# A change to a kernel

A Trainium2 kernel in raw Bass. Each change is traced through the code before it is run; then its result is given, and at the end why.

## The inputs

From the reference program:

~~~python
kernel_name = 'mk_decoder_preln_d1_seqx_r4_34af18'
~~~

The reference program's inputs, by name, type and shape:

~~~text
x: float32 [4, 512, 512]
ctx_1024: float32 [4, 512, 256]
L0_attn_Wq: float32 [512, 512]
L0_attn_bq: float32 [512]
L0_attn_Wk: float32 [512, 64]
L0_attn_bk: float32 [64]
L0_attn_Wv: float32 [512, 64]
L0_attn_bv: float32 [64]
L0_attn_Wo: float32 [512, 512]
L0_attn_bo: float32 [512]
L0_xattn_in_proj_w: float32 [512, 256]
L0_xattn_conv_w: float32 [512, 1, 4]
L0_xattn_conv_b: float32 [512]
L0_xattn_x_proj_w: float32 [48, 512]
L0_xattn_dt_proj_w: float32 [512, 16]
L0_xattn_dt_proj_b: float32 [512]
L0_xattn_A_log: float32 [512, 16]
L0_xattn_D: float32 [512]
L0_ffn_router_weight: float32 [16, 512]
L0_ffn_e_bias: float32 [16]
L0_ffn_w_up: float32 [16, 512, 256]
L0_ffn_w_down: float32 [16, 256, 512]
L0_ffn_shared_up: float32 [512, 1024]
L0_ffn_shared_down: float32 [1024, 512]
~~~

## The kernel

This version passes the check below. Parts that the changes do not touch are left out, as marked.

~~~python
import concourse.bass as bass
from concourse import mybir
from contextlib import ExitStack
F32 = mybir.dt.float32
BF16 = mybir.dt.bfloat16
I32 = mybir.dt.int32
U32 = mybir.dt.uint32
ALU = mybir.AluOpType
ACT = mybir.ActivationFunctionType
AX = mybir.AxisListType
P = 128
B, T, D = 4, 512, 512
DC = 256
H, KV, DH = 16, 2, 32
N, R, TAPS = 16, 16, 4
NT = T // P
KD = D // P
KC = DC // P
STEPS = B * H
HPK = H // KV
# ... lines 21 to 26 stand in the diff
SLOTS = SLOT_TILES * P
def settle(eng, sem):
    eng.sem_inc(sem, 1)
class Track:
    def __init__(self, nc, ctx, name, names, credit=0):
        self.sem = ctx.enter_context(nc.semaphore(name))
        self.index = {n: k for k, n in enumerate(names)}
        self.n, self.credit, self.next = len(names), credit, 0
    def start(self, eng):
        if self.credit:
            eng.sem_inc(self.sem, self.credit * self.n)
    def done(self, instruction, name):
        assert self.index[name] == self.next % self.n, (name, self.next % self.n)
        self.next += 1
        instruction.then_inc(self.sem, 1)
    def wait(self, eng, it, name):
        eng.wait_ge(self.sem, (it + self.credit) * self.n + self.index[name] + 1)
def project(nc, d, keep):
    ctx = ExitStack()
    with ctx:
        def sb(name, shape, dt=F32):
            return ctx.enter_context(nc.sbuf_tensor(name, shape, dt))
        ident = keep["ident"]
        wq = sb("wq", [P, KD, D])
        wk = sb("wk", [P, KD, KV * DH])
        wv = sb("wv", [P, KD, KV * DH])
        w_in = sb("w_in", [P, KC, D])
        w_x = sb("w_x", [P, KD, R + 2 * N])
        w_dt = sb("w_dt", [R, D])
        bq = sb("bq", [P, KD])
        bk = sb("bk", [KV * DH, 1])
        bv = sb("bv", [P, KV * DH])
        conv_w = sb("conv_w", [P, KD, TAPS])
        conv_b = sb("conv_b", [P, KD])
        dt_b = sb("dt_b", [P, KD])
        skip_d = sb("skip_d", [P, KD])
        a_log = sb("a_log", [P, KD, N])
        eps = sb("eps", [P, 1])
        def work(n):
            return keep["attn"][:, n, :].rearrange("p (k t) -> p k t", k=KD)
        xt = work(0)
        x_n_t = work(1)
# ... lines 69 to 75 stand in the diff
        u = work(3)
        ex = sb("ex", [P, KD, T])
        ln = sb("ln", [P, KD, T])
        rows = sb("rows", [R + N, T])
        dt_low = rows[0:R, :]
        k_stage = ln[0:KV * DH, 0, :]
        w1 = xp[:, :, TAPS - 1:]
        du_skip = x_n_t
        bank = [ctx.enter_context(nc.psum_tensor(f"pa{i}", [P, 512], F32)) for i in range(8)]
        s_w = ctx.enter_context(nc.semaphore("a_weights"))
        s_const = ctx.enter_context(nc.semaphore("a_const"))
# ... lines 87 to 93 stand in the diff
        pe_t = Track(nc, ctx, "a_pe", [f"in{j}" for j in four] + [f"xT{k}" for k in four] + [f"q{m}" for m in four]
                     + ["k", "v", "rows", "C"] + [f"Du{l}" for l in four]
                     + [f"dt{j}" for j in four], 1)
        act_t = Track(nc, ctx, "a_act", [f"xp{j}" for j in four] + ["sd"] + [f"xT{k}" for k in four]
                      + [f"q{m}" for m in four] + ["silu", "rows", "C"] + [f"Du{l}" for l in four]
# ... lines 99 to 107 stand in the diff
        @block.sync
        def _(sp):
            def load_batch(b):
                pe_t.wait(sp, b - 1, "xT3")
                sp.dma_start(xt[:, :, :], d["x"][b, :, :].rearrange("(t p) c -> p t c", p=P)).then_inc(s_x, 16)
                pe_t.wait(sp, b - 1, "in3")
# ... lines 114 to 121 stand in the diff
            w(wk[:, :, :], d["wk"].rearrange("(k p) n -> p k n", p=P))
            w(wv[:, :, :], d["wv"].rearrange("(k p) n -> p k n", p=P))
            w(w_x[:, :, :], d["w_x"].rearrange("(k p) n -> p k n", p=P))
            w(w_dt[:, :], d["w_dt"])
            w(bk[:, :], d["bk"].rearrange("(n a) -> n a", a=1))
            w(bv[:, :], d["bv"].rearrange("(a n) -> a n", a=1).broadcast_to([P, KV * DH]))
            w(a_log[:, :, :], d["a_log"].rearrange("(k p) n -> p k n", p=P))
            for out, name in ((bq, "bq"), (conv_b, "conv_b"), (dt_b, "dt_b"), (skip_d, "skip_d")):
# ... lines 130 to 144 stand in the diff
            pool.memset(ident[:, :], 0.0).then_inc(s_const, 1)
            pool.wait_ge(s_const, 1)
            pool.affine_select(out=ident[:, :], in_=ident[:, :], compare_op=ALU.not_equal, fill=1.0, base=0,
# ... lines 148 to 152 left out
            pool.memset(xp[:, :, 0:TAPS - 1], 0.0).then_inc(s_const, 1)
            pool.memset(eps[:, :], EPS).then_inc(s_const, 1)
            pool.wait_ge(s_const, 6)
# ... lines 156 to 161 stand in the diff
                    pool_t.done(pool.tensor_tensor(keep["du"][:, b, j * T:(j + 1) * T], keep["dt"][:, b, j * T:(j + 1) * T],
                                                   u[:, j, :], ALU.mult), f"du{j}")
        @block.tensor
        def _(pe):
# ... lines 166 to 168 left out
            def group(out, pairs):
                for n, (l, r) in enumerate(pairs):
                    last = pe.matmul(out, l, r, start=(n == 0), stop=(n == len(pairs) - 1))
                return last
            with pe.Fori(0, B) as b:
# ... lines 174 to 191 left out
                for m in four:
                    if m < 2:
                        act_t.wait(pe, b - 1, f"Du{m + 2}")
# ... lines 195 to 197 left out
                pe_t.done(group(bank[4][0:KV * DH, :], [(wk[:, k, :], x_n_t[:, k, :]) for k in four]), "k")
# ... lines 199 to 202 left out
                pe_t.done(group(bank[0][0:R + N, :], [(w_x[:, k, 0:R + N], u[:, k, :]) for k in four]), "rows")
                for t in four:
                    last = group(bank[1][:, t * N:(t + 1) * N], [(u[:, k, t * P:(t + 1) * P], w_x[:, k, R + N:]) for k in four])
                pe_t.done(last, "C")
                for l in four:
                    if l < 2:
                        act_t.wait(pe, b, f"q{l + 2}")
                    else:
                        act_t.wait(pe, b, f"Du{l - 2}")
# ... lines 212 to 215 left out
                    pe_t.done(last, f"Du{l}")
# ... lines 217 to 222 left out
        def _(act):
# ... lines 224 to 227 left out
            act.activation(bq[:, :], bq[:, :], ACT.Copy, scale=DH ** -0.5).then_inc(a_log_ready, 1)
            act.wait_ge(a_log_ready, 2)
            with act.Fori(0, B) as b:
                for j in four:
                    pe_t.wait(act, b, f"in{j}")
                    dve_t.wait(act, b - 1, f"rest{j}")
                    act_t.done(act.activation(xp[:, j, TAPS - 1:], bank[j][:, :], ACT.Copy), f"xp{j}")
                dve_t.wait(act, b, "ag3")
                act_t.done(act.activation(rstd[:, :], mean_var[:, :, 1], ACT.Sqrt, bias=eps[:, 0:1]), "sd")
                for k in four:
                    pe_t.wait(act, b, f"xT{k}")
# ... lines 239 to 248 stand in the diff
                dve_t.wait(act, b - 1, "Du3")
                pool_t.wait(act, b - 1, "du3")
                act_t.done(act.activation(u[:, :, :], xc[:, :, :], ACT.Silu), "silu")
                pe_t.wait(act, b, "rows")
                pe_t.wait(act, b - 1, "dt3")
                act.wait_ge(s_b, b * 16 + 16)
                act_t.done(act.activation(rows[:, :], bank[0][0:R + N, :], ACT.Copy), "rows")
                pe_t.wait(act, b, "C")
                act_t.done(act.activation(keep["c_m"][:, b, :].rearrange("p (n t) -> p t n", t=NT),
                                          bank[1][:, 0:NT * N].rearrange("p (t n) -> p t n", t=NT), ACT.Copy), "C")
                for l in four:
                    pe_t.wait(act, b, f"Du{l}")
                    act_t.done(act.activation(keep["acc"][:, b, l * D:(l + 1) * D], bank[6 + l % 2][:, :], ACT.Copy), f"Du{l}")
                for j in four:
                    dve_t.wait(act, b, f"x{j}")
# ... lines 264 to 270 stand in the diff
        @block.vector
        def _(dve):
            dve_t.start(dve)
# ... lines 274 to 276 left out
            for b in range(B):
                dve.tensor_scalar(keep["a_flat"][:, b * N * KD:(b + 1) * N * KD].rearrange("p (n k) -> p k n", k=KD),
                                  a_log[:, :, :], -1.0, None, ALU.mult).then_inc(a_log_ready, 1)
            with dve.Fori(0, B) as b:
# ... lines 281 to 283 left out
                for t in four:
                    dve_t.wait(dve, b, f"st{t}")
                    settle(dve, s_settle)
                    dve_t.done(dve.bn_aggr(mean_var[:, t, :], stats[:, t, :]), f"ag{t}")
                for k in range(TAPS):
                    for j in four:
                        tap = TAPS - 1 - k
                        if k == 0:
# ... lines 292 to 294 left out
                            ins = dve.tensor_scalar(xc[:, j, :], xp[:, j, tap:tap + T], conv_w[:, j, tap:tap + 1],
                                                    conv_b[:, j:j + 1], ALU.mult, ALU.add)
                        else:
                            dve_t.wait(dve, b, f"c{k - 1}{j}")
                            ins = dve.scalar_tensor_tensor(xc[:, j, :], xp[:, j, tap:tap + T], conv_w[:, j, tap:tap + 1],
                                                           xc[:, j, :], ALU.mult, ALU.add)
# ... lines 301 to 304 left out
                for t in four:
                    dve_t.done(dve.tensor_scalar(xt[:, t, :], xt[:, t, :], mean_var[:, t, 0:1], rstd[:, t:t + 1],
                                                 ALU.subtract, ALU.mult), f"xn{t}")
# ... lines 308 to 318 stand in the diff
                for j in four:
                    pe_t.wait(dve, b, f"dt{j}")
                    dve_t.done(dve.tensor_scalar(keep["dt"][:, b, j * T:(j + 1) * T], bank[2 + j % 2][:, :], dt_b[:, j:j + 1],
                                                 None, ALU.add), f"x{j}")
                for j in four:
                    act_t.wait(dve, b, f"exp{j}")
                    dve_t.done(dve.tensor_scalar(w1[:, j, :], ex[:, j, :], 1.0, 1.0, ALU.add, ALU.subtract), f"w1{j}")
                act_t.wait(dve, b, "ln3")
                for j in four:
                    dve_t.wait(dve, b, f"w1{j}")
                    dve_t.done(dve.tensor_tensor(ex[:, j, :], ex[:, j, :], w1[:, j, :], ALU.subtract), f"rest{j}")
                for j in four:
                    dve_t.wait(dve, b, f"rest{j}")
                    dve_t.done(dve.tensor_tensor(ln[:, j, :], ln[:, j, :], ex[:, j, :], ALU.add), f"sum{j}")
                for j in four:
                    dt = keep["dt"][:, b, j * T:(j + 1) * T]
                    dve_t.wait(dve, b, f"sum{j}")
                    dve_t.done(dve.scalar_tensor_tensor(dt, dt, 0.0, ln[:, j, :], ALU.max, ALU.add), f"dt{j}")
def mix(nc, d, keep):
    ctx = ExitStack()
    with ctx:
# ... lines 340 to 348 stand in the diff
        prob_t = [sb(f"prob_t{s}", [P, T]) for s in range(2)]
# ... lines 350 to 355 stand in the diff
        def pb(name):
            return ctx.enter_context(nc.psum_tensor(name, [P, 512], F32))
        sc = [pb(f"sc{i}") for i in range(2)]
        da = [pb(f"da{i}") for i in range(2)]
        yb = [pb(f"yb{i}") for i in range(2)]
        tb = pb("tb")
        ob = pb("ob")
        four = range(4)
# ... lines 364 to 376 stand in the diff
            step(0, 0, (True, False, False))
            step(1, 1, (True, True, False))
            with eng.Fori(2, STEPS - 1, 2) as i:
                step(i, 0, (True, True, True))
                step(i + 1, 1, (True, True, True))
            step(STEPS, 0, (False, True, True))
            step(STEPS + 1, 1, (False, False, True))
        block = ctx.enter_context(nc.Block())
        @block.sync
# ... lines 386 to 394 stand in the diff
            sp.wait_ge(s_zero, 1)
            with sp.Fori(0, SLOT_TILES + 1) as n:
                sp.dma_start(d["sorted_tiles"][n, :, :].rearrange("p (a c) -> p a c", c=P),
                             zero[:, :, :].broadcast_to([P, D // P, P])).then_inc(s_fill, 16)
            sp.wait_ge(s_fill, 16 * (SLOT_TILES + 1))
        @block.gpsimd
# ... lines 401 to 431 stand in the diff
                        act_l.wait(pe, i - 1 if j else i - 2, f"pt{(j - 1) % 4}")
                        for t in range(j + 1):
                            last = pe.transpose(tb[:, t * P:(t + 1) * P], prob[s1][:, off[j] + t * P:off[j] + (t + 1) * P], ident[:, :])
                        pe_l.done(last, f"pt{j}")
# ... lines 436 to 442 stand in the diff
                        act_l.wait(pe, i - 1, f"pt{j}")
                        if j == 0:
                            dve_2.wait(pe, i - 2, "out")
                        for t in range(j + 1):
                            last = pe.matmul(ob[:, s1 * P + j * DH:s1 * P + (j + 1) * DH], prob_t[j % 2][:, t * P:(t + 1) * P],
                                             keep["v"][:, (i - 1) // HPK, t * DH:(t + 1) * DH], start=(t == 0), stop=(t == j))
                        pe_l.done(last, f"pv{j}")
            run(pe, step)
        @block.scalar
        def _(act):
            act_m.start(act)
            act_l.start(act)
            def step(i, s, parts):
                main, lag, _ = parts
                for j in four:
                    if main:
                        dve_m.wait(act, i if j >= 2 else i - 1, f"scan{(j - 2) % 4}")
                        act_m.done(act.activation(da[j % 2][:, :], keep["dt"][:, i // N, j * T:(j + 1) * T], ACT.Exp,
                                                  scale=keep["a_flat"][:, bass.ds(i * KD + j, 1)]), f"a{j}")
                    if lag:
                        pe_l.wait(act, i - 1, f"pt{j}")
                        pe_l.wait(act, i - 1 if j >= 2 else i - 2, f"pv{(j - 2) % 4}")
                        act_l.done(act.activation(prob_t[j % 2][:, 0:(j + 1) * P], tb[:, 0:(j + 1) * P], ACT.Copy), f"pt{j}")
                    if main:
                        dve_m.wait(act, i, f"max{j}")
# ... lines 468 to 473 stand in the diff
            dve_m.start(dve)
            dve_l.start(dve)
            dve_2.start(dve)
            def step(i, s, parts):
                main, lag, last = parts
                if last:
                    pe_l.wait(dve, i - 2, "pv3")
                    dve_2.done(dve.reciprocal(rinv[:, :], row_sum[s][:, :]), "rinv")
                    dve_2.wait(dve, i - 2, "rinv")
                    dve_2.done(dve.tensor_tensor(
                        keep["attn"][:, (i - 2) // H, :].rearrange("p (t h c) -> p t h c", t=NT, h=H)[:, :, (i - 2) % H, :],
                        ob[:, s * P:(s + 1) * P].rearrange("p (t c) -> p t c", t=NT),
                        rinv[:, :].rearrange("p (t a) -> p t a", a=1).broadcast_to([P, NT, DH]), ALU.mult), "out")
                for j in four:
                    if main:
                        pe_m.wait(dve, i, f"qk{j}")
                        act_m.wait(dve, i - 2, f"p{j}")
                        dve_m.done(dve.tensor_reduce(neg_max[s][:, j:j + 1], sc[j % 2][:, 0:(j + 1) * P], AX.X, ALU.max, negate=True), f"max{j}")
# ... lines 492 to 499 stand in the diff
                        dve_l.done(dve.scalar_tensor_tensor(acc, yb[j % 2][:, :], keep["c_flat"][:, bass.ds((i - 1) * NT + j, 1)],
                                                            acc, ALU.mult, ALU.add), f"acc{j}")
            run(dve, step)
def close(nc, d, keep):
    ctx = ExitStack()
    with ctx:
        def sb(name, shape, dt=F32):
            return ctx.enter_context(nc.sbuf_tensor(name, shape, dt))
        ident = keep["ident"]
        FK = FS // P
        wo = sb("wo", [P, KD, D])
        s_up = sb("s_up", [P, KD, FS])
        s_down = sb("s_down", [P, FK, D])
        w_r = sb("w_r", [P, KD, E])
        bo = sb("bo", [P, D])
        eps = sb("eps_c", [P, 1])
        x1 = sb("x1", [P, NT, D])
        z = sb("z", [P, NT, D])
        tr = sb("tr", [P, KD, T])
        h_t = sb("h_t", [P, FK, T])
        attn_b = h_t[:, 0:NT, :]
        stats = sb("stats_c", [P, NT, 6])
        mean_var = sb("mean_var_c", [P, NT, 2])
        rstd = sb("rstd_c", [P, NT])
        relu = [sb(f"relu{s}", [P, T]) for s in range(2)]
        bank = [ctx.enter_context(nc.psum_tensor(f"pc{i}", [P, 512], F32)) for i in range(8)]
        four, eight = range(4), range(FK)
        s_w = ctx.enter_context(nc.semaphore("c_weights"))
        s_eps = ctx.enter_context(nc.semaphore("c_eps"))
        s_settle_dve = ctx.enter_context(nc.semaphore("c_settle_dve"))
        s_settle_pool = ctx.enter_context(nc.semaphore("c_settle_pool"))
        s_x = ctx.enter_context(nc.semaphore("c_x"))
        pe_t = Track(nc, ctx, "c_pe", [f"aT{k}" for k in four] + [f"wo{t}" for t in four] + [f"zT{l}" for l in four]
                     + [f"nT{k}" for k in four] + ["logit"] + [f"up{m}" for m in eight] + [f"down{t}" for t in four], 1)
        act_t = Track(nc, ctx, "c_act", [f"aT{k}" for k in four] + ["sd1", "silu", "sd2"] + [f"nT{k}" for k in four]
                      + [f"relu{m}" for m in eight], 1)
        dve_t = Track(nc, ctx, "c_dve", [f"x1{t}" for t in four]
# ... lines 537 to 540 left out
        pool_t = Track(nc, ctx, "c_pool", ["attn", "xbo", "keep"] + [f"sq{m}" for m in eight], 1)
# ... lines 542 to 574 left out
        def _(pe):
# ... lines 576 to 581 left out
            with pe.Fori(0, B) as b:
                pool_t.wait(pe, b, "attn")
# ... lines 584 to 617 left out
                pool_t.wait(pe, b, f"sq{FK - 1}")
# ... lines 619 to 623 left out
        def _(act):
            act_t.start(act)
            act.wait_ge(s_eps, 1)
            with act.Fori(0, B) as b:
# ... lines 628 to 640 left out
                for m in eight:
                    pe_t.wait(act, b, f"up{m}")
                    pool_t.wait(act, b if m >= 2 else b - 1, f"sq{(m - 2) % FK}")
                    act_t.done(act.activation(relu[m % 2][:, :], bank[6 + m % 2][:, :], ACT.Relu), f"relu{m}")
        @block.vector
        def _(dve):
            dve_t.start(dve)
            dve.wait_ge(s_eps, 1)
            def norm(b, n, src, names):
# ... lines 650 to 661 left out
                if n == 1:
                    pool_t.wait(dve, b - 1, "keep")
# ... lines 664 to 669 left out
            with dve.Fori(0, B) as b:
                pool_t.wait(dve, b, "xbo")
# ... lines 672 to 675 left out
                for l in four:
                    pe_t.wait(dve, b, f"zT{l}")
                    acc = keep["acc"][:, b, l * D:(l + 1) * D]
# ... lines 679 to 681 left out
                    dve_t.done(dve.tensor_tensor(x1[:, l, :], x1[:, l, :], keep["acc"][:, b, l * D:(l + 1) * D], ALU.add), f"x2{l}")
# ... lines 683 to 687 left out
                    dve_t.done(dve.tensor_tensor(keep["acc"][:, b, t * D:(t + 1) * D], bank[4 + t % 2][:, :], x1[:, t, :], ALU.add), f"base{t}")
def experts(nc, d, keep):
    ctx = ExitStack()
    with ctx:
        def sb(name, shape, dt=F32):
            return ctx.enter_context(nc.sbuf_tensor(name, shape, dt))
# ... lines 694 to 717 left out
        bias = sb("bias", [P, E])
        s_w = ctx.enter_context(nc.semaphore("d_weights"))
        s_b = ctx.enter_context(nc.semaphore("d_bias"))
        s_done = ctx.enter_context(nc.semaphore("d_routed"))
        s_sc = ctx.enter_context(nc.semaphore("d_scatter"))
# ... lines 723 to 727 left out
def route(nc, d, keep, ctx, r):
    TT, GS = B * NT, E // GR
    def sb(name, shape, dt=F32):
        return ctx.enter_context(nc.sbuf_tensor(name, shape, dt))
# ... lines 732 to 752 left out
    s_c = ctx.enter_context(nc.semaphore("d_const"))
    s_ch = ctx.enter_context(nc.semaphore("d_chain"))
    s_e = ctx.enter_context(nc.semaphore("d_exp"))
    s_cnt = ctx.enter_context(nc.semaphore("d_count"))
    s_pre = ctx.enter_context(nc.semaphore("d_prefix"))
    block = ctx.enter_context(nc.Block())
    @block.sync
    def _(sp):
        sp.dma_start(r["bias"][:, :], d["e_bias"].rearrange("(a n) -> a n", a=1).broadcast_to([P, E])).then_inc(r["s_b"], 16)
# ... lines 762 to 767 left out
        sp.wait_ge(r["s_b"], 16)
    @block.scalar
    def _(act):
        act.activation(prob, keep["logits"][:, :, :].rearrange("p b (t e) -> p (b t) e", t=NT), ACT.Exp, scale=-1.0).then_inc(s_e, 1)
# ... lines 772 to 797 left out
    def _(dve):
# ... lines 799 to 811 left out
        dve.wait_ge(r["s_b"], 16)
# ... lines 813 to 853 left out
        dve.tensor_tensor(count_bf[:, :].rearrange("p (t e) -> p t e", e=E), hot[0], hot[1], ALU.add).then_inc(s_cnt, 1)
# ... lines 855 to 878 left out
def tiles(nc, d, keep, ctx, r):
    def sb(name, shape, dt=F32):
        return ctx.enter_context(nc.sbuf_tensor(name, shape, dt))
# ... lines 882 to 890 left out
    bank = [ctx.enter_context(nc.psum_tensor(f"pe{i}", [P, 512], F32)) for i in range(8)]
    s_x = [ctx.enter_context(nc.semaphore(f"e_x{s}")) for s in range(2)]
    s_y = [ctx.enter_context(nc.semaphore(f"e_y{s}")) for s in range(2)]
    s_g = [ctx.enter_context(nc.semaphore(f"e_g{s}")) for s in range(2)]
    s_o = ctx.enter_context(nc.semaphore("e_out"))
    pe_m = Track(nc, ctx, "e_pe_main", ["up"], 2)
    pe_x = Track(nc, ctx, "e_pe_x", ["xT"], 2)
    pe_l = Track(nc, ctx, "e_pe_lag", ["hT", "down"], 2)
    act_x = Track(nc, ctx, "e_act_x", ["xT"], 2)
    act_l = Track(nc, ctx, "e_act_lag", ["y"], 2)
    dve_m = Track(nc, ctx, "e_dve_main", ["relu", "sq"], 2)
    dve_l = Track(nc, ctx, "e_dve_lag", ["hT"], 2)
# ... lines 903 to 914 left out
    def _(sp):
# ... lines 916 to 918 left out
        def store(i, s):
            act_l.wait(sp, i, "y")
            sp.dma_start(d["sorted_y_tiles"][i, :, :], y[s]).then_inc(s_y[s], 16)
        for s in range(2):
            sp.sem_inc(s_y[s], 16)
# ... lines 924 to 931 left out
        with sp.Fori(0, B) as b:
            for t in range(NT):
                pair.wait(sp, b * NT + t, "second")
                sp.dma_start(d["out"][b, t * P:(t + 1) * P, :], keep["acc"][:, b, t * D:(t + 1) * D]).then_inc(s_o, 16)
# ... lines 936 to 947 left out
    def _(pe):
# ... lines 949 to 952 left out
        def step(i, s, parts):
            ahead, main, lag = parts
            s1 = 1 - s
            if lag:
                dve_m.wait(pe, i - 1, "sq")
                dve_l.wait(pe, i - 3, "hT")
                for f in range(FK):
                    last = pe.transpose(bank[4 + s1][:, f * P:(f + 1) * P], h[s1][:, f * P:(f + 1) * P], ident[:, :])
                pe_l.done(last, "hT")
            if main:
                e = expert(i)
                act_x.wait(pe, i, "xT")
                dve_m.wait(pe, i - 2, "relu")
                for k in range(KD):
                    last = pe.matmul(bank[2 + s][:, 0:FE], x_t[s][:, k * P:(k + 1) * P], r["w_up"][:, e, k * FE:(k + 1) * FE],
                                     start=(k == 0), stop=(k == KD - 1))
                pe_m.done(last, "up")
            if lag:
                e = expert(i - 1)
                dve_l.wait(pe, i - 1, "hT")
                act_l.wait(pe, i - 3, "y")
                for f in range(FK):
                    last = pe.matmul(bank[6 + s1][:, :], h_t[s1][:, f * P:(f + 1) * P], r["w_down"][:, e, f * D:(f + 1) * D],
                                     start=(f == 0), stop=(f == FK - 1))
                pe_l.done(last, "down")
            if ahead:
                pe.wait_ge(s_x[s1], ((i + 1) // 2) * 16 + 16)
                act_x.wait(pe, i - 1, "xT")
                for k in range(KD):
                    last = pe.transpose(bank[s1][:, k * P:(k + 1) * P], x_in[s1][:, k * P:(k + 1) * P], ident[:, :])
                pe_x.done(last, "xT")
        run(pe, step)
    @block.scalar
    def _(act):
        act_x.start(act)
        act_l.start(act)
        def step(i, s, parts):
            ahead, main, lag = parts
            s1 = 1 - s
            if lag:
                pe_l.wait(act, i - 1, "down")
                act.wait_ge(s_y[s1], (i - 1) // 2 * 16 + 16)
                act_l.done(act.activation(y[s1], bank[6 + s1][:, :], ACT.Copy), "y")
            if ahead:
                pe_x.wait(act, i + 1, "xT")
                pe_m.wait(act, i - 1, "up")
                act_x.done(act.activation(x_t[s1], bank[s1][:, :], ACT.Copy), "xT")
        run(act, step)
    @block.vector
    def _(dve):
# ... lines 1003 to 1005 left out
        def step(i, s, parts):
            ahead, main, lag = parts
            s1 = 1 - s
            if lag:
                pe_l.wait(dve, i - 1, "hT")
                pe_l.wait(dve, i - 3, "down")
                dve_l.done(dve.tensor_copy(h_t[s1], bank[4 + s1][:, 0:FE]), "hT")
            if main:
                pe_m.wait(dve, i, "up")
                pe_l.wait(dve, i - 2, "hT")
                dve_m.done(dve.tensor_scalar(h[s], bank[2 + s][:, 0:FE], 0.0, None, ALU.max), "relu")
                dve_m.wait(dve, i, "relu")
                dve_m.done(dve.tensor_tensor(h[s], h[s], h[s], ALU.mult), "sq")
        run(dve, step)
        for t in range(TT):
            dve.wait_ge(s_g[t % 2], 32 * (t // 2 + 1))
            acc = keep["acc"][:, t // NT, (t % NT) * D:(t % NT + 1) * D]
            for k in range(2):
                if k == 1:
                    pair.wait(dve, t, "first")
                pair.done(dve.scalar_tensor_tensor(acc, back[2 * (t % 2) + k], r["weight"][k][:, t:t + 1], acc, ALU.mult, ALU.add),
                          ("first", "second")[k])
def decoder_layer(nc, d):
    with ExitStack() as ctx:
        def sb(name, shape, dt=F32):
            return ctx.enter_context(nc.sbuf_tensor(name, shape, dt))
        keep = {
# ... lines 1033 to 1035 left out
            "logits": sb("logits", [P, B, NT * E]),
            "acc": sb("acc", [P, B, NT * D]),
            "attn": sb("attn", [P, B, NT * D]),
        }
        with ExitStack() as scan:
            def sb2(name, shape, dt=F32):
# ... lines 1042 to 1048 stand in the diff
            keep["c_flat"] = keep["c_m"][:, :, :].rearrange("p b n -> p (b n)")
            project(nc, d, keep)
            mix(nc, d, keep)
        close(nc, d, keep)
        experts(nc, d, keep)
def kernel(**inputs):
# ... lines 1055 to 1058 left out
    def channels(v):
        return v.reshape(KD, P).T
    ins = {
        "x": a["x"], "ctx_t": a["ctx_1024"].transpose(0, 2, 1),
        "wq": a["L0_attn_Wq"], "wk": a["L0_attn_Wk"], "wv": a["L0_attn_Wv"], "wo": a["L0_attn_Wo"],
        "bq": channels(a["L0_attn_bq"]).reshape(-1), "bk": a["L0_attn_bk"], "bv": a["L0_attn_bv"], "bo": a["L0_attn_bo"],
        "w_in": a["L0_xattn_in_proj_w"].T, "conv_w": a["L0_xattn_conv_w"],
        "conv_b": channels(a["L0_xattn_conv_b"]).reshape(-1), "w_x": a["L0_xattn_x_proj_w"].T,
        "w_dt": a["L0_xattn_dt_proj_w"].T, "dt_b": channels(a["L0_xattn_dt_proj_b"]).reshape(-1),
        "a_log": a["L0_xattn_A_log"], "skip_d": channels(a["L0_xattn_D"]).reshape(-1),
        "w_r": a["L0_ffn_router_weight"].T, "e_bias": a["L0_ffn_e_bias"],
# ... lines 1070 to 1073 left out
    arrays, d = {}, {}
    for name, v in ins.items():
        v = np.ascontiguousarray(v)
# ... lines 1077 to 1086 stand in the diff
    d["sorted_y"] = nc.dram_tensor("sorted_y", (SLOTS, D), F32, kind="Internal").ap()
    d["sorted_y_tiles"] = d["sorted_y"].rearrange("(n p) c -> n p c", p=P)
    decoder_layer(nc, d)
    r = run_bass_kernel_spmd(nc, [arrays], core_ids=[0])
    return r.results[0]["out_dram"]
~~~

## The check

Each version is built for the chip and then run in the instruction-level simulator with its race detector on. The run must end, and the outputs must be finite and agree with the reference within bounds. A version can fail by a data race, a semaphore race, a deadlock, NaN or inf, wrong values, a read of memory that it has not written, or a refusal by the build. The simulator fills memory that was never written with NaN and refuses most reads of bytes that still belong to an earlier tile.

## Change 1, to the kernel above

~~~diff
--- before.py
+++ after.py
@@ -21,6 +21,7 @@
 E, FE, FS = 16, 256, 1024
 GR = 4
 EPS = 1e-5
+PARTS = 3
 MASKED = -1e30
 BIG = 1e30
 SLOT_TILES = (B * T * 2 + E * (P - 1)) // P
@@ -69,7 +70,9 @@
         stats = sb("stats", [P, NT, 6])
         mean_var = sb("mean_var", [P, NT, 2])
         rstd = sb("rstd", [P, NT])
-        q_stage = sb("q_stage", [P, KD, T])
+        q_stage = [sb(f"q_stage{s}", [P, T]) for s in range(2)]
+        q_parts = [sb(f"q_parts{s}", [P, PARTS, T], BF16) for s in range(2)]
+        k_parts = sb("k_parts", [KV * DH, PARTS, T], BF16)
         ctx_t = sb("ctx_t", [P, KC, T])
         xp = sb("xp", [P, KD, TAPS - 1 + T])
         xc = work(2)
@@ -87,7 +90,7 @@
         s_settle = ctx.enter_context(nc.semaphore("a_settle"))
         s_x = ctx.enter_context(nc.semaphore("a_x"))
         s_c = ctx.enter_context(nc.semaphore("a_ctx"))
-        s_q = ctx.enter_context(nc.semaphore("a_q"))
+        s_q = [ctx.enter_context(nc.semaphore(f"a_q{s}")) for s in range(2)]
         s_k = ctx.enter_context(nc.semaphore("a_k"))
         s_b = ctx.enter_context(nc.semaphore("a_b"))
         four = range(4)
@@ -99,9 +102,11 @@
                       + [f"{w}{j}" for j in four for w in ("abs", "exp")] + [f"ln{j}" for j in four], 1)
         dve_t = Track(nc, ctx, "a_dve", [f"st{t}" for t in four] + [f"ag{t}" for t in four]
                       + [f"c{k}{j}" for k in range(TAPS) for j in four] + ["rstd"] + [f"xn{t}" for t in four]
-                      + ["k", "v"] + [f"Du{j}" for j in four] + [f"x{j}" for j in four]
+                      + ["k", "kp0", "v"] + [f"qp{n}{m}" for h in (0, 2) for n in range(PARTS) for m in (h, h + 1)]
+                      + ["kp1", "kp2"] + [f"Du{j}" for j in four] + [f"x{j}" for j in four]
                       + [f"{w}{j}" for w in ("w1", "rest", "sum", "dt") for j in four], 1)
-        pool_t = Track(nc, ctx, "a_pool", [f"du{j}" for j in four], 1)
+        pool_t = Track(nc, ctx, "a_pool", ["ks0"] + [f"qs{n}{m}" for h in (0, 2) for n in range(2) for m in (h, h + 1)] + ["ks1"]
+                       + [f"du{j}" for j in four], 1)
         a_log_ready = ctx.enter_context(nc.semaphore("a_alog"))
         block = ctx.enter_context(nc.Block())
         WEIGHTS = 14
@@ -114,8 +119,8 @@
                 sp.dma_start(ctx_t[:, :, :], d["ctx_t"][b, :, :].rearrange("(k p) t -> p k t", p=P)).then_inc(s_c, 16)
             def w(out, in_):
                 sp.dma_start(out, in_).then_inc(s_w, 16)
-            sp.sem_inc(s_q, 16)
-            sp.sem_inc(s_b, 16)
+            for sem in (*s_q, s_k, s_b):
+                sp.sem_inc(sem, 16)
             w(w_in[:, :, :], d["w_in"].rearrange("(k p) n -> p k n", p=P))
             w(conv_w[:, :, :], d["conv_w"].rearrange("(k p) o n -> p k (o n)", p=P))
             w(wq[:, :, :], d["wq"].rearrange("(k p) n -> p k n", p=P))
@@ -130,15 +135,18 @@
                 w(out[:, :], d[name].rearrange("(p k) -> p k", p=P))
             with sp.Fori(0, B) as b:
                 load_batch(b)
-                act_t.wait(sp, b, "q3")
-                sp.dma_start(d["q_t"][b, :, :, :].rearrange("m p t -> p m t"), q_stage[:, :, :]).then_inc(s_q, 16)
-                dve_t.wait(sp, b, "k")
-                for kv in range(KV):
-                    sp.dma_start(keep["k_t"][:, b * KV + kv, :], ln[kv * DH:(kv + 1) * DH, 0, :]).then_inc(s_k, 16)
+                for m in four:
+                    dve_t.wait(sp, b, f"qp{PARTS - 1}{m}")
+                    for h in range(P // DH):
+                        sp.dma_start(d["q_parts"][b, m * (P // DH) + h, :, :, :].rearrange("n c t -> c n t"),
+                                     q_parts[m % 2][h * DH:(h + 1) * DH, :, :]).then_inc(s_q[m % 2], 16)
+                dve_t.wait(sp, b, f"kp{PARTS - 1}")
+                sp.dma_start(d["k_parts"][:, b, :, :].rearrange("n p t -> p n t"), k_parts[:, :, :]).then_inc(s_k, 16)
                 act_t.wait(sp, b, "rows")
                 sp.dma_start(d["b_rows"][b, :, :], rows[R:, :]).then_inc(s_b, 16)
-            sp.wait_ge(s_q, 16 * (B + 1))
-            sp.wait_ge(s_k, 32 * B)
+            for s in range(2):
+                sp.wait_ge(s_q[s], 16 * (H // 2 * B + 1))
+            sp.wait_ge(s_k, 16 * (B + 1))
             sp.wait_ge(s_b, 16 * (B + 1))
         @block.gpsimd
         def _(pool):
@@ -156,6 +164,17 @@
             pool.tensor_copy(keep["ident_bf"][:, :], ident[:, :]).then_inc(s_const, 1)
             pool_t.start(pool)
             with pool.Fori(0, B) as b:
+                def rest(rem, part, name):
+                    pool_t.done(pool.tensor_tensor(rem, rem, part, ALU.subtract), name)
+                dve_t.wait(pool, b, "kp0")
+                rest(k_stage, k_parts[:, 0, :], "ks0")
+                for half in (0, 2):
+                    for n in range(2):
+                        for m in (half, half + 1):
+                            dve_t.wait(pool, b, f"qp{n}{m}")
+                            rest(q_stage[m % 2][:, :], q_parts[m % 2][:, n, :], f"qs{n}{m}")
+                dve_t.wait(pool, b, "kp1")
+                rest(k_stage, k_parts[:, 1, :], "ks1")
                 act_t.wait(pool, b, "silu")
                 for j in four:
                     dve_t.wait(pool, b, f"dt{j}")
@@ -239,10 +258,10 @@
                     if k == 0:
                         pe_t.wait(act, b - 1, "Du3")
                     act_t.done(act.activation(x_n_t[:, k, :], bank[4 + k % 2][:, :], ACT.Copy), f"xT{k}")
-                act.wait_ge(s_q, b * 16 + 16)
                 for m in four:
                     pe_t.wait(act, b, f"q{m}")
-                    act_t.done(act.activation(q_stage[:, m, :], bank[6 + m % 2][:, :], ACT.Identity, bias=bq[:, m:m + 1],
+                    dve_t.wait(act, b if m >= 2 else b - 1, f"qp{PARTS - 1}{(m - 2) % 4}")
+                    act_t.done(act.activation(q_stage[m % 2][:, :], bank[6 + m % 2][:, :], ACT.Identity, bias=bq[:, m:m + 1],
                                               scale=DH ** -0.5), f"q{m}")
                 dve_t.wait(act, b, "c33")
                 pe_t.wait(act, b - 1, "C")
@@ -264,7 +283,7 @@
                     act_t.done(act.activation(ex[:, j, :], keep["dt"][:, b, j * T:(j + 1) * T], ACT.Abs), f"abs{j}")
                     act_t.wait(act, b, f"abs{j}")
                     act_t.done(act.activation(ex[:, j, :], ex[:, j, :], ACT.Exp, scale=-1.0), f"exp{j}")
-                act.wait_ge(s_k, b * 32 + 32)
+                dve_t.wait(act, b, f"kp{PARTS - 1}")
                 for j in four:
                     act_t.wait(act, b, f"exp{j}")
                     act_t.done(act.activation(ln[:, j, :], ex[:, j, :], ACT.Ln, bias=1.0), f"ln{j}")
@@ -308,11 +327,27 @@
                 pe_t.wait(dve, b, "k")
                 dve_t.wait(dve, b - 1, "dt3")
                 dve_t.done(dve.tensor_scalar(k_stage, bank[4][0:KV * DH, :], bk[:, 0:1], None, ALU.add), "k")
+                dve.wait_ge(s_k, b * 16 + 16)
+                dve_t.wait(dve, b, "k")
+                dve_t.done(dve.tensor_copy(k_parts[:, 0, :], k_stage), "kp0")
                 pe_t.wait(dve, b, "v")
                 dve_t.done(dve.tensor_tensor(
                     keep["v"][:, :, :].rearrange("p (b g) (t c) -> p b t g c", g=KV, t=NT)[:, b, :, :, :],
                     bank[5][:, 0:NT * KV * DH].rearrange("p (t g c) -> p t g c", t=NT, g=KV),
                     bv[:, :].rearrange("p (a g c) -> p a g c", a=1, g=KV).broadcast_to([P, NT, KV, DH]), ALU.add), "v")
+                for half in (0, 2):
+                    for n in range(PARTS):
+                        for m in (half, half + 1):
+                            if n == 0:
+                                act_t.wait(dve, b, f"q{m}")
+                                dve.wait_ge(s_q[m % 2], (2 * b + half // 2) * 16 * (P // DH) + 16)
+                            else:
+                                pool_t.wait(dve, b, f"qs{n - 1}{m}")
+                            dve_t.done(dve.tensor_copy(q_parts[m % 2][:, n, :], q_stage[m % 2][:, :]), f"qp{n}{m}")
+                pool_t.wait(dve, b, "ks0")
+                dve_t.done(dve.tensor_copy(k_parts[:, 1, :], k_stage), "kp1")
+                pool_t.wait(dve, b, "ks1")
+                dve_t.done(dve.tensor_copy(k_parts[:, 2, :], k_stage), "kp2")
                 act_t.wait(dve, b, "silu")
                 for j in four:
                     dve_t.done(dve.tensor_scalar(du_skip[:, j, :], u[:, j, :], skip_d[:, j:j + 1], None, ALU.mult), f"Du{j}")
@@ -340,9 +375,10 @@
         def sb(name, shape, dt=F32):
             return ctx.enter_context(nc.sbuf_tensor(name, shape, dt))
         ident, ident_bf, mask = keep["ident"], keep["ident_bf"], keep["mask"]
-        q_t = [sb(f"q_t{s}", [DH, T]) for s in range(2)]
+        q_t = [sb(f"q_t{s}", [P, 2, T], BF16) for s in range(2)]
+        k_t = sb("k_t", [P, B * KV, 2, T], BF16)
         b_all = [sb(f"b_all{s}", [P, T]) for s in range(2)]
-        dbu = [sb(f"dbu{s}", [P, KD, T]) for s in range(2)]
+        dbu = sb("dbu", [P, KD, T])
         state = [sb(f"state{s}", [P, KD, T]) for s in range(2)]
         PW = P * NT * (NT + 1) // 2
         prob = [sb(f"prob{s}", [P, PW]) for s in range(2)]
@@ -350,6 +386,7 @@
         neg_max = [sb(f"neg_max{s}", [P, NT]) for s in range(2)]
         row_sum = [sb(f"row_sum{s}", [P, NT]) for s in range(3)]
         rinv = sb("rinv", [P, NT])
+        cy = [sb(f"cy{s}", [P, D]) for s in range(2)]
         zero = sb("zero", [P, 1, P])
         s_zero = ctx.enter_context(nc.semaphore("b_zero"))
         s_fill = ctx.enter_context(nc.semaphore("b_fill"))
@@ -364,13 +401,14 @@
         off = [P * j * (j + 1) // 2 for j in four]
         s_q = [ctx.enter_context(nc.semaphore(f"b_q{s}")) for s in range(2)]
         s_b = [ctx.enter_context(nc.semaphore(f"b_b{s}")) for s in range(2)]
-        s_settle = ctx.enter_context(nc.semaphore("b_settle"))
+        s_k = ctx.enter_context(nc.semaphore("b_k"))
         pe_m = Track(nc, ctx, "b_pe_main", [f"qk{j}" for j in four], 2)
         pe_l = Track(nc, ctx, "b_pe_lag", [f"{w}{j}" for j in four for w in ("pt", "y", "pv")], 2)
         act_m = Track(nc, ctx, "b_act_main", [f"{w}{j}" for j in four for w in ("a", "p")], 2)
-        act_l = Track(nc, ctx, "b_act_lag", [f"pt{j}" for j in four], 2)
+        act_l = Track(nc, ctx, "b_act_lag", ["pt0", "pt1", "cy1", "pt2", "pt3", "cy3"], 2)
         dve_m = Track(nc, ctx, "b_dve_main", [f"{w}{j}" for j in four for w in ("max", "scan")], 2)
-        dve_l = Track(nc, ctx, "b_dve_lag", [f"acc{j}" for j in four], 2)
+        dve_l = Track(nc, ctx, "b_dve_lag", ["acc0", "acc2"], 2)
+        pool_l = Track(nc, ctx, "b_pool_lag", ["acc1", "acc3"], 2)
         dve_2 = Track(nc, ctx, "b_dve_last", ["rinv", "out"], 2)
         pool_m = Track(nc, ctx, "b_pool", [f"m{l}" for l in four], 2)
         def run(eng, step, tail=True):
@@ -386,9 +424,16 @@
         def _(sp):
             def load(i, s):
                 pe_m.wait(sp, i - 2, "qk3")
-                sp.dma_start(q_t[s][:, :], d["q_rows"][i, :, :]).then_inc(s_q[s], 16)
+                q = d["q_heads"][i, :, :, :]
+                sp.dma_start(q_t[s][0:PARTS * DH, :, :],
+                             q.rearrange("n c (a t) -> (n c) a t", a=1).broadcast_to([PARTS * DH, 2, T])).then_inc(s_q[s], 16)
+                sp.dma_start(q_t[s][PARTS * DH:P, :, :], q[0:2, :, :].rearrange("n c t -> c n t")).then_inc(s_q[s], 16)
                 pool_m.wait(sp, i - 2, "m3")
                 sp.dma_start(b_all[s][:, :], d["b_flat"][bass.ds(i, 1), :].broadcast_to([P, T])).then_inc(s_b[s], 16)
+            with sp.Fori(0, B * KV) as g:
+                for row, parts in enumerate((slice(0, PARTS, 2), slice(0, 2), slice(0, 2), slice(1, PARTS))):
+                    sp.dma_start(k_t[row * DH:(row + 1) * DH, g, :, :],
+                                 d["k_rows"][parts, g, :, :].rearrange("n c t -> c n t")).then_inc(s_k, 16)
             with sp.Fori(0, STEPS - 1, 2) as i:
                 load(i, 0)
                 load(i + 1, 1)
@@ -401,31 +446,50 @@
         def _(pool):
             pool_m.start(pool)
             pool.memset(zero[:, :, :], 0.0).then_inc(s_zero, 1)
-            def weigh(i, s):
-                pool.wait_ge(s_b[s], i // 2 * 16 + 16)
-                for j in four:
-                    dve_m.wait(pool, i - 2, f"scan{j}")
-                    pool_m.done(pool.tensor_tensor(dbu[s][:, j, :], keep["du"][:, i // N, j * T:(j + 1) * T],
-                                                   b_all[s][:, :], ALU.mult), f"m{j}")
-            with pool.Fori(0, STEPS - 1, 2) as i:
-                weigh(i, 0)
-                weigh(i + 1, 1)
+            pool_l.start(pool)
+            def weigh(i, s, j):
+                if j == 0:
+                    pool.wait_ge(s_b[s], i // 2 * 16 + 16)
+                dve_m.wait(pool, i - 1, f"scan{j}")
+                pool_m.done(pool.tensor_tensor(dbu[:, j, :], keep["du"][:, i // N, j * T:(j + 1) * T],
+                                               b_all[s][:, :], ALU.mult), f"m{j}")
+            def add(i, l):
+                act_l.wait(pool, i, f"cy{l}")
+                pool_l.wait(pool, i - 1, f"acc{l}")
+                acc = keep["acc"][:, i // N, l * D:(l + 1) * D]
+                pool_l.done(pool.tensor_tensor(acc, acc, cy[l // 2][:, :], ALU.add), f"acc{l}")
+            def step(i, s, more=True, lag=True):
+                for half in range(2):
+                    if more:
+                        weigh(i + 1, 1 - s, 2 * half)
+                        weigh(i + 1, 1 - s, 2 * half + 1)
+                    if lag:
+                        add(i - 1, 2 * half + 1)
+            for j in four:
+                weigh(0, 0, j)
+            step(0, 0, True, False)
+            with pool.Fori(1, STEPS - 2, 2) as i:
+                step(i, 1)
+                step(i + 1, 0)
+            step(STEPS - 1, 1, False, True)
+            step(STEPS, 0, False, True)
         @block.tensor
         def _(pe):
             pe_m.start(pe)
             pe_l.start(pe)
+            pe.wait_ge(s_k, 16 * 4 * B * KV)
             def step(i, s, parts):
                 main, lag, _ = parts
                 s1 = 1 - s
                 for j in four:
                     if main:
                         if j == 0:
-                            pe.wait_ge(s_q[s], i // 2 * 16 + 16)
+                            pe.wait_ge(s_q[s], i // 2 * 32 + 32)
                         act_m.wait(pe, i if j >= 2 else i - 1, f"p{(j - 2) % 4}")
                         n = (j + 1) * P
-                        settle(pe, s_settle)
-                        pe.matmul(sc[j % 2][:, 0:n], q_t[s][:, j * P:(j + 1) * P], keep["k_t"][:, i // HPK, 0:n],
-                                  start=True, stop=False)
+                        for n_pass in range(2):
+                            pe.matmul(sc[j % 2][:, 0:n], q_t[s][:, n_pass, j * P:(j + 1) * P], k_t[:, i // HPK, n_pass, 0:n],
+                                      start=(n_pass == 0), stop=False)
                         pe_m.done(pe.matmul(sc[j % 2][:, n - P:n], ident_bf[:, :], mask[:, :], start=False, stop=True), f"qk{j}")
                     if lag:
                         act_m.wait(pe, i - 1, f"p{j}")
@@ -436,7 +500,10 @@
                     if lag:
                         if j == 0:
                             dve_m.wait(pe, i - 1, "scan3")
-                        dve_l.wait(pe, i - 1 if j >= 2 else i - 2, f"acc{(j - 2) % 4}")
+                        if j % 2:
+                            act_l.wait(pe, i - 1 if j >= 2 else i - 2, f"cy{(j - 2) % 4}")
+                        else:
+                            dve_l.wait(pe, i - 1 if j >= 2 else i - 2, f"acc{(j - 2) % 4}")
                         for k in four:
                             last = pe.transpose(yb[j % 2][:, k * P:(k + 1) * P], state[s1][:, k, j * P:(j + 1) * P], ident[:, :])
                         pe_l.done(last, f"y{j}")
@@ -468,6 +535,11 @@
                         pe_l.wait(act, i - 2, f"pt{j}")
                         act_m.done(act.activation(prob[s][:, off[j]:off[j] + (j + 1) * P], sc[j % 2][:, 0:(j + 1) * P], ACT.Exp,
                                                   bias=neg_max[s][:, j:j + 1], accum_out=row_sum[s][:, j:j + 1]), f"p{j}")
+                    if lag and j % 2:
+                        pe_l.wait(act, i - 1, f"y{j}")
+                        pool_l.wait(act, i - 2, f"acc{j}")
+                        act_l.done(act.activation(cy[j // 2][:, :], yb[1][:, :], ACT.Copy,
+                                                  scale=keep["c_flat"][:, bass.ds((i - 1) * NT + j, 1)]), f"cy{j}")
             run(act, step)
         @block.vector
         def _(dve):
@@ -492,8 +564,8 @@
                         act_m.wait(dve, i, f"a{j}")
                         pool_m.wait(dve, i, f"m{j}")
                         pe_l.wait(dve, i - 2, "y3")
-                        dve_m.done(dve.tensor_tensor_scan(state[s][:, j, :], da[j % 2][:, :], dbu[s][:, j, :], 0.0, ALU.mult, ALU.add), f"scan{j}")
-                    if lag:
+                        dve_m.done(dve.tensor_tensor_scan(state[s][:, j, :], da[j % 2][:, :], dbu[:, j, :], 0.0, ALU.mult, ALU.add), f"scan{j}")
+                    if lag and j % 2 == 0:
                         pe_l.wait(dve, i - 1, f"y{j}")
                         dve_l.wait(dve, i - 2, f"acc{j}")
                         acc = keep["acc"][:, (i - 1) // N, j * D:(j + 1) * D]
@@ -1042,7 +1114,6 @@
                 return scan.enter_context(nc.sbuf_tensor(name, shape, dt))
             keep["dt"] = sb2("dt", [P, B, KD * T])
             keep["du"] = sb2("du", [P, B, KD * T])
-            keep["k_t"] = sb2("k_t", [DH, B * KV, T])
             keep["v"] = sb2("v", [P, B * KV, NT * DH])
             keep["c_m"] = sb2("c_m", [P, B, N * NT])
             keep["a_flat"] = sb2("a_flat", [P, B * N * KD])
@@ -1077,10 +1148,12 @@
         arrays[f"in_{name}"] = v
         d[name] = nc.dram_tensor(f"in_{name}", v.shape, mybir.dt.from_np(v.dtype), kind="ExternalInput").ap()
     d["out"] = nc.dram_tensor("out_dram", (B, T, D), F32, kind="ExternalOutput").ap()
-    d["q_t"] = nc.dram_tensor("q_scratch", (B, KD, P, T), F32, kind="Internal").ap()
+    d["q_parts"] = nc.dram_tensor("q_scratch", (B, H, PARTS, DH, T), BF16, kind="Internal").ap()
+    d["k_parts"] = nc.dram_tensor("k_scratch", (PARTS, B, KV * DH, T), BF16, kind="Internal").ap()
     d["b_rows"] = nc.dram_tensor("b_scratch", (B, N, T), F32, kind="Internal").ap()
     d["b_flat"] = d["b_rows"].rearrange("b n t -> (b n) t")
-    d["q_rows"] = d["q_t"].rearrange("b m (h c) t -> (b m h) c t", c=DH)
+    d["q_heads"] = d["q_parts"].rearrange("b h n c t -> (b h) n c t")
+    d["k_rows"] = d["k_parts"].rearrange("n b (g c) t -> n (b g) c t", c=DH)
     rows = (SLOT_TILES + 1) * P
     d["sorted_x"] = nc.dram_tensor("sorted_x", (rows, D), F32, kind="Internal").ap()
     d["sorted_tiles"] = d["sorted_x"].rearrange("(n p) c -> n p c", p=P)
~~~

### Trace

**Step 1. The hunks.**
- `PARTS = 3` is new.
- project: `q_stage` becomes two [P,T] fp32 tiles. `q_parts` (two, bf16) and `k_parts` [64,3,T] are new. `s_q` becomes a pair.
- Tracks: `dve_t` gains kp and qp names, and `pool_t` gains ks and qs names.
- SP: `s_q` and `s_k` are credited, twelve-way q stores and a k store go to DRAM, and the end counts change.
- Pool: subtractions on `q_stage` and `k_stage`. ACT: new waits before q and before ln. DVE: bf16 copies.
- mix: `q_t` [P,2,T] and `k_t` [P,8,2,T] are bf16, `dbu` is single, `cy` is a pair, `s_k` is added and `s_settle` goes. `act_l`, `dve_l` and `pool_l` are renamed or added.
- mix SP: stacked loads. Pool: weighing one step ahead plus odd adds. PE: two bf16 passes. ACT: `cy`. DVE: even adds only.
- `keep["k_t"]` goes, and the DRAM scratch views change.

**Step 2. Track order in project.** DVE issues k, kp0, v, then per half n=0..2 and m=half, half+1, then kp1, kp2, Du. The name list has the same order. Pool issues ks0, qs00, qs01, qs10, qs11, the same for 2 and 3, then ks1 and du. That matches, so the assertion in `done` holds.

**Step 3. Is `q_stage` overwritten early?** ACT q2 writes slot 0 after `qp20` of this b, and q0 waits for `qp22` of b-1. `qp20` follows `qs10`, so the Pool reads of slot 0 are done too. At b=0 the threshold is idx+1, which the credit of one round covers. Each DVE copy with n>0 waits for `qs{n-1}{m}`, and each Pool subtraction waits for `qp{n}{m}`. The alternation is closed in both directions.

**Step 4. `q_parts` against its stores.** Each m makes 4 DMAs, 64 counts, on `s_q[m%2]`. DVE waits for (2b+half//2)*64+16. For b=0 that is 16, then 80. For b=1 it is 144 and 208. For b=3, half 2, it is 464. These equal everything issued so far on that semaphore, because SP issues the next group only after the later `qp2m`. No partial counts can stand in for one another. The end is 16*(8*4+1)=528, and 16+8*64=528.

**Step 5. `k_stage`, an alias of `ln`.** DVE k waits for its own dt3 of b-1, and kp0 waits for k. Pool ks0 waits for kp0, kp1 for ks0, ks1 for kp1, and kp2 for ks1. ACT Ln waits for `kp2` before it writes `ln`. `k_parts` is guarded by `s_k` at b*16+16 with credit 16. One store per batch ends at 80=16*(B+1). No reader of `ln` lost its guard.

**Step 6. Can project deadlock?** ACT q2 now needs DVE qp20, which sits behind DVE k and v, which need PE k and v. Those follow PE q3. The in-loop waits of q2 and q3 are left out; q2 and q3 reuse banks 6 and 7, which ACT q0 and q1 free, and those run first. The waits before PE v are also left out. In the printed part nothing before v needs ACT q2. Pool starts b after du3 of b-1, which depends only on b-1. No printed cycle exists.

**Step 7. DRAM layout.** Row m*4+h holds channels m*128+h*32+c, so `q_heads` index b*16+h is right. `q_parts` source slices are [32,3,512] against c n t [32,3,512]. `k_rows` merges b and g with strides 64T and 32T, which is uniform. Project's SP waits for both full counts before its block ends, so mix reads finished data.

**Step 8. Products.** `q_t` rows 0-95 hold q0, q1, q2 in both passes, and rows 96-127 hold q0 then q1. `k_t` slices give (k0,k2), (k0,k1), (k0,k1), (k1,k2). Pass 0 is q0k0+q1k0+q2k0+q0k1. Pass 1 is q0k2+q1k1+q2k1+q1k2. Only q2k2 is missing, which is negligible. All 128 rows of both tiles are written, so nothing unwritten enters the array. `i // HPK` is b*2+h//8, correct. The group opens with start on n_pass 0, covering columns 0:n, and the mask matmul adds to the last 128. Operands are bf16 on both sides and the output is one fp32 bank at most.

**Step 9. Load counts in mix.** Each load adds 32 to `s_q[s]`, and PE waits for i//2*32+32: 32 at i=0 and 1, 1024 at i=62. Reload waits for qk3 of i-2, after PE has met that count. `s_k` gets 8*4*16=512, and PE waits for 512 once. Does removing `settle(pe, ...)` open anything? It signals no other engine and no wait on `b_settle` stands in the printed lines; completion is ordered by the remaining waits.

**Step 10. Single `dbu`.** Pool writes slice j for i+1 after `scan{j}` of i. DVE scan j of i+1 waits for `m{j}` of i+1. Pool: weigh 0, step 0 weighs 1, the loop i=1,3..61 weighs 2..63. Adds cover 0 in step 1 through 63 in step 64. `weigh(i + 1, 1 - s, ...)` with i=1 uses slot 0 and threshold 1*16+16=32, item 2. The b load waits for m3 of i-2, so `b_all` is safe.

**Step 11. Odd outputs through ACT and Pool.** ACT order is pt0, pt1, cy1, pt2, pt3, cy3, as named. `cy[j//2]` for item i-1 waits for Pool acc of i-2. Pool waits for cy of its item and its own previous acc. PE y1 waits for cy3 of i-2, and y3 for cy1 of i-1, so `yb[1]` is free each time. `yb[0]` goes by acc2 of i-2 and acc0 of i-1. Pool touches only `acc` slices 1 and 3, DVE 0 and 2, all in SBUF, and Pool never reads PSUM.

**Step 12. Cycle in mix?** ACT cy1 in step i needs Pool acc1 of i-2, issued in Pool step i-1 after scans 0 and 1 of i-1. Those are one step back. DVE scan j of i needs m{j} of i, also from Pool step i-1. PE y3 in step i needs cy1 of step i, which waits for y1 and stands behind ACT's wait for max1, both earlier. At the end ACT step 64 needs Pool acc of 62, from Pool step 63. Every edge points back.

**Step 13. Space and operands.** project loses 16 KiB of `k_t` and gains about 5 KiB. mix changes by +16-16-8+4 KiB. Pool subtracts bf16 from fp32 in SBUF. `ACT.Copy` takes a [P,1] scale, which the Trainium skill's "ScalarE: Activation LUTs" allows for an ACTIVATE as a pointer operand. The step-2 slice of `k_rows` is a plain DRAM stride.

**Step 14. Weighing.** No fault was found. The riskiest new access is ACT's overwrite of `cy` and read of `yb[1]`, closed by `pool_l.wait(act, i - 2, f"acc{j}")` and PE's `act_l.wait(... f"cy{(j - 2) % 4}")`. Remaining doubt lies in the builder's acceptance of the Copy scale and in the omitted PE waits. The forecast is a pass.

Verdict before the run: it passes the check (chance of passing: 86 in 100).

### Result

The version passed the check.

## Why change 1 passed

A near version deadlocked:

~~~text
DeadlockException: Deadlock detected!
simulate(): machine quiescent with 46 timeline(s) still parked — deadlock:
  core 0 I-246: parked on SemWait { wait: SyncWait { sync_type: semaphore, id: 111, ant_name: Some("a_dve"), wait_mode: sem_ge_reg, wait_value: None, wait_reg: Some("Pool_tmp_243") }, receive_overhead_ns: 35 }
  core 0 I-4493: parked on SemWait { wait: SyncWait { sync_type: semaphore, id: 111, ant_name: Some("a_dve"), wait_mode: sem_ge_reg, wait_value: None, wait_reg: Some("SP_tmp_97") }, receive_overhead_ns: 0 }
[cut]
~~~

From that version to this one:

~~~diff
--- before.py
+++ after.py
@@ -103,6 +103,6 @@
         dve_t = Track(nc, ctx, "a_dve", [f"st{t}" for t in four] + [f"ag{t}" for t in four]
                       + [f"c{k}{j}" for k in range(TAPS) for j in four] + ["rstd"] + [f"xn{t}" for t in four]
-                      + ["k", "kp0", "v"] + [f"Du{j}" for j in four] + [f"qp{n}{m}" for h in (0, 2) for n in range(PARTS) for m in (h, h + 1)]
-                      + ["kp1", "kp2"] + [f"x{j}" for j in four]
+                      + ["k", "kp0", "v"] + [f"qp{n}{m}" for h in (0, 2) for n in range(PARTS) for m in (h, h + 1)]
+                      + ["kp1", "kp2"] + [f"Du{j}" for j in four] + [f"x{j}" for j in four]
                       + [f"{w}{j}" for w in ("w1", "rest", "sum", "dt") for j in four], 1)
         pool_t = Track(nc, ctx, "a_pool", ["ks0"] + [f"qs{n}{m}" for h in (0, 2) for n in range(2) for m in (h, h + 1)] + ["ks1"]
@@ -336,7 +336,4 @@
                     bank[5][:, 0:NT * KV * DH].rearrange("p (t g c) -> p t g c", t=NT, g=KV),
                     bv[:, :].rearrange("p (a g c) -> p a g c", a=1, g=KV).broadcast_to([P, NT, KV, DH]), ALU.add), "v")
-                act_t.wait(dve, b, "silu")
-                for j in four:
-                    dve_t.done(dve.tensor_scalar(du_skip[:, j, :], u[:, j, :], skip_d[:, j:j + 1], None, ALU.mult), f"Du{j}")
                 for half in (0, 2):
                     for n in range(PARTS):
@@ -352,4 +349,7 @@
                 pool_t.wait(dve, b, "ks1")
                 dve_t.done(dve.tensor_copy(k_parts[:, 2, :], k_stage), "kp2")
+                act_t.wait(dve, b, "silu")
+                for j in four:
+                    dve_t.done(dve.tensor_scalar(du_skip[:, j, :], u[:, j, :], skip_d[:, j:j + 1], None, ALU.mult), f"Du{j}")
                 for j in four:
                     pe_t.wait(dve, b, f"dt{j}")
~~~

In project the tightest place is the split of q. ACT's q2 may overwrite slot 0 only after `dve_t.wait(act, b if m >= 2 else b - 1, f"qp{PARTS - 1}{(m - 2) % 4}")`, so q2 needs `qp20` of the same batch. ACT issues `"silu"` only after q3. DVE must therefore issue at least the `qp` copies of the first half, up to `qp20` and `qp21`, before it waits for silu. In this version `act_t.wait(dve, b, "silu")` stands after the `qp` loops and `kp2`, so the loop of waits is open.

In the near version that wait stood before the `qp` loops. DVE waited for silu, ACT was held at q2 for `qp20`, and `qp20` lay behind DVE's wait. This cycle follows from the code. The message prints one Pool wait and one SP wait on `a_dve`. They are likely Pool waiting for `qp00` and SP for `qp20`; the ACT and DVE waits are not printed, and 46 timelines are parked. The `Track` names moved with the issue order, so the counts fit in both versions.

The rule comes from the code: a wait in an engine's stream blocks what follows it.

On a chip. No chip run of this version is shown, and a pass in the simulator leaves that open.

The trace in hindsight. The forecast was right. Step 6 decided it, but incompletely: it follows q2 to `qp20`, k and v and finds no printed cycle, yet never tests the place of DVE's silu wait, the edge that deadlocks the near version. It also leans on left-out PE waits. Step 1 is false: "twelve-way q stores" are four m times four heads, 16 DMAs per batch, as step 4's 64 counts per m imply. Step 14 names `cy` and `yb[1]` as the riskiest access; the near run points to q2 and silu instead. The pass settles, for build and simulator, the doubts about the Copy scale and the omitted PE waits.

To carry over. When a staging buffer shrinks to two slots, the producer gains a wait on the consumer's release; check that the consumer's stream has no earlier wait on something the producer issues only after that point.
